# A change to a kernel

A Trainium2 kernel in Tile for eight cores. Each change is traced through the code before it is run; then its result is given, and at the end why.

## The inputs

From the reference program:

~~~python
kernel_name = 'mk_prb_d1_jaxref_r4_78d7f6'
_drawn_inputs = setup_float32
def setup_float32(seed: int=0):
    np.random.seed(seed)
    _w = jnp.asarray
    def _L0_attn_setup():
        import jax, jax.numpy as jnp
        import numpy as np
        D_MODEL = 256
        D_STATE = 16
        D_CONV = 4
        EXPAND = 2
        D_INNER = D_MODEL * EXPAND
        B_SZ = 2
        SEQ = 1024
        key = jax.random.key(0)
        ks = jax.random.split(key, 11)
        rn = lambda i, shape, scale=1.0: jax.random.normal(ks[i], shape, jnp.float32) * scale
        return {'x': rn(0, (B_SZ, SEQ, D_MODEL)), 'W_in': rn(1, (D_MODEL, D_INNER), D_MODEL ** (-0.5)), 'b_in': rn(2, (D_INNER,), 0.01), 'conv_w': rn(3, (D_INNER, 1, D_CONV), 0.1), 'conv_b': rn(4, (D_INNER,), 0.01), 'A': rn(5, (D_STATE, D_STATE), 0.1), 'Bp': rn(6, (D_STATE,)), 'Cp': rn(7, (D_STATE,)), 'Dp': rn(8, (1,)), 'W_out': rn(9, (D_INNER, D_MODEL), D_INNER ** (-0.5)), 'b_out': rn(10, (D_MODEL,), 0.01)}
    _L0_attn_in = _L0_attn_setup()
    def _L0_ffn_setup():
        import jax, jax.numpy as jnp
        import numpy as np
        NUM_HEADS = 16
        TOP_K = 2
        key = jax.random.key(0)
        ks = jax.random.split(key, 5)
        B, S, D, E = (4, 512, 256, 8)
        scale = 0.02
        return {'x': jax.random.normal(ks[0], (B, S, D), dtype=jnp.float32), 'W_qkv': jax.random.normal(ks[1], (D, 3 * D), dtype=jnp.float32) * scale, 'b_qkv': jnp.zeros((3 * D,), dtype=jnp.float32), 'W_gate': jax.random.normal(ks[2], (D, E), dtype=jnp.float32) * scale, 'b_gate': jnp.zeros((E,), dtype=jnp.float32), 'W_experts': jax.random.normal(ks[3], (E, D, D), dtype=jnp.float32) * scale, 'b_experts': jnp.zeros((E, D), dtype=jnp.float32)}
    _L0_ffn_in = _L0_ffn_setup()
    _d = {'L0_attn_x': _L0_attn_in['x'], 'L0_attn_W_in': _L0_attn_in['W_in'], 'L0_attn_b_in': _L0_attn_in['b_in'], 'L0_attn_conv_w': _L0_attn_in['conv_w'], 'L0_attn_conv_b': _L0_attn_in['conv_b'], 'L0_attn_A': _L0_attn_in['A'], 'L0_attn_Bp': _L0_attn_in['Bp'], 'L0_attn_Cp': _L0_attn_in['Cp'], 'L0_attn_Dp': _L0_attn_in['Dp'], 'L0_attn_W_out': _L0_attn_in['W_out'], 'L0_attn_b_out': _L0_attn_in['b_out'], 'L0_ffn_W_qkv': _L0_ffn_in['W_qkv'], 'L0_ffn_b_qkv': _L0_ffn_in['b_qkv'], 'L0_ffn_W_gate': _L0_ffn_in['W_gate'], 'L0_ffn_b_gate': _L0_ffn_in['b_gate'], 'L0_ffn_W_experts': _L0_ffn_in['W_experts'], 'L0_ffn_b_experts': _L0_ffn_in['b_experts']}
    _x0 = _d['L0_attn_x']
    _d['L0_attn_x'] = jax.random.normal(jax.random.fold_in(jax.random.key(0), 1), (8, 512, 256), dtype=_x0.dtype)
    del _x0
    return _d
def setup_float32(seed=0):
    import zlib
    import numpy as np
    out = dict(_drawn_inputs(seed))
    spreads = {'L0_ffn_b_qkv': (0.0, 0.1),
     'L0_ffn_b_gate': (0.0, 0.273),
     'L0_ffn_b_experts': (0.0, 0.361)}
    factors = {'L0_attn_b_in': 8.0, 'L0_attn_b_out': 6.082, 'L0_ffn_W_qkv': 4.433}
    for name, (base, spread) in spreads.items():
        noise = np.random.default_rng([zlib.crc32(name.encode()), seed]).standard_normal(out[name].shape)
        drawn = base * np.exp(spread * noise) if base else spread * noise
        out[name] = jnp.asarray(drawn.astype(out[name].dtype))
    for name, factor in factors.items():
        out[name] = (out[name] * factor).astype(out[name].dtype)
    return out
def setup_inputs():
    return {k: jnp.asarray(v).astype(jnp.bfloat16) for k, v in setup_float32(0).items()}
~~~

## The kernel

This version passes the check below.

~~~python
import concourse.bass as bass
import concourse.tile as tile
from concourse import mybir
from concourse.libnrt import PhysicalAddress, get_dma_mask_from_physical, logical_to_physical_core_id
BF = mybir.dt.bfloat16
F32 = mybir.dt.float32
ALU = mybir.AluOpType
AF = mybir.ActivationFunctionType
AX = mybir.AxisListType
ENG = mybir.EngineType
ALL = ("core_a", "core_b", "hbm")
def input_shard_spec():
    return {"L0_attn_x": (ALL, None, None)}
def kernel(tc: tile.TileContext, ins: dict, outs: list) -> None:
    nc = tc.nc
    with (
        tc.sbuf_pool(name="const", bufs=1) as cp,
        tc.sbuf_pool(name="work", bufs=2) as wp,
        tc.sbuf_pool(name="pt", bufs=64) as ptp,
        tc.psum_pool(name="sc", bufs=5) as scp,
        tc.psum_pool(name="mm", bufs=1) as mmp,
    ):
        with tc.manual_schedule(engines={ENG.PE, ENG.Activation, ENG.DVE, ENG.Pool, ENG.SP}):
            o_sb, every = _body(tc, nc, ins, cp, wp, ptp, scp, mmp)
            _gather(tc, nc, outs[0], o_sb, every)
def _gather(tc, nc, out, o_sb, every):
    ts = bass.ts
    with tc.collective(replica_groups=[list(range(8))], shared_outs=[e[:] for e in every], sems=4) as cc:
        for arm in tc.SwitchCoreId([ENG.Pool, ENG.SP], n=128):
            rank = arm.logical % 8
            base = arm.logical - rank
            dst = PhysicalAddress.from_phys(logical_to_physical_core_id(base))
            if rank == 0:
                cc.wait_entry_barrier(synchronizes=[e[:] for e in every])
                total = 0
                for r in range(1, 8):
                    m = get_dma_mask_from_physical(logical_to_physical_core_id(base + r), dst.phys)
                    total += bin(m).count("1")
                for s in range(4):
                    nc.sync.dma_start(out=out[0, ts(s, 128), :], in_=o_sb[s][:])
                    cc.wait_inc(cc.sems[s], total, acquire=[every[s][:]])
                    nc.sync.dma_start(out=out[1:8, ts(s, 128), :].rearrange("r p d -> p r d"), in_=every[s][:])
            else:
                mask = get_dma_mask_from_physical(int(arm) % 128, dst.phys)
                for s in range(4):
                    cc.remote_dma(every[s][:, rank - 1, :], o_sb[s][:], remote_sem=cc.sems[s],
                                  pid=dst.pnc, routing_id=dst.rid, dma_engine_mask=mask)
GUARD = 65536.0
POOL_CONV = (0,)
class _Stage:
    def __init__(self, name, engs, fn, deps, alloc, free, prio, bonus, lag):
        self.name, self.engs, self.fn, self.deps = name, engs, fn, deps
        self.alloc, self.free, self.prio, self.bonus, self.lag = alloc, free, prio, bonus, lag
    def run(self):
        self.fn(self.eng, self.bank)
def _order(stages, clock, banks, filler=None):
    clock, banks = dict(clock), dict(banks)
    lat = 0.12
    done, order, todo = {}, [], list(stages)
    holder = {h: b for b, h in banks.items() if isinstance(h, str)}
    while todo:
        best = None
        for t in todo:
            if any(d not in done for d in t.deps):
                continue
            bank, ready = None, 0.0
            if t.alloc:
                free = [(at, b) for b, at in banks.items() if not isinstance(at, str)]
                if not free:
                    continue
                ready, bank = min(free)
            for eng, cost in t.engs.items():
                at = max([clock[eng], ready] + [done[d][0] + (lat if done[d][1] != eng else 0.06) for d in t.deps])
                key = (at - t.bonus + (cost if len(t.engs) > 1 else 0.0) * 0.5, t.prio)
                if at <= clock[eng] + t.bonus:
                    key = (clock[eng], t.prio)
                if best is None or key < best[0]:
                    best = (key, t, eng, cost, at, bank)
        _, t, eng, cost, at, bank = best
        if eng == "PE" and at - clock["PE"] > 0.35:
            idle = [b for b, when in banks.items() if not isinstance(when, str) and when <= clock["PE"]]
            if idle:
                keep = _Stage("warm", {"PE": 0.0}, filler, (), None, None, 0, 0, 0)
                n = int((at - clock["PE"] - 0.1) / 0.24)
                keep.eng, keep.bank, keep.at = n, idle[0], clock["PE"]
                order.append(keep)
                banks[idle[0]] = clock["PE"] + 0.24 * n
                if t.alloc and bank == idle[0]:
                    at = max(at, banks[bank])
        t.eng, t.bank = eng, bank
        end = at + cost
        clock[eng] = end
        done[t.name] = (end + t.lag, eng)
        if t.alloc:
            holder[t.alloc] = bank
            banks[bank] = t.alloc
        if t.free:
            banks[holder.pop(t.free)] = end + lat
        t.at = at
        order.append(t)
        todo.remove(t)
    return order
def _body(tc, nc, ins, cp, wp, ptp, scp, mmp):
    ts = bass.ts
    V, P, S, T = nc.vector, nc.gpsimd, nc.scalar, nc.tensor
    kp = nc.dram_tensor("kp_scratch", [1, 640], BF)
    cd = nc.dram_tensor("c_scratch", [32, 128], BF)
    x = ins["L0_attn_x"]
    x_sb = cp.tile([128, 4, 256], BF, name="x_sb")
    xv = x[0, :, :].rearrange("(s p) d -> p s d", p=128)
    nc.sync.dma_start(out=x_sb[:, 0:2, :], in_=xv[:, 0:2, :])
    nc.scalar.dma_start(out=x_sb[:, 2:4, :], in_=xv[:, 2:4, :])
    a_bf = cp.tile([16, 32], BF, name="a_bf")
    A = ins["L0_attn_A"]
    wqkv = cp.tile([128, 2, 768], BF, name="wqkv")
    wv = ins["L0_ffn_W_qkv"][:, :].rearrange("(c p) n -> p c n", p=128)
    nc.sync.dma_start(out=wqkv[:, :, 0:512], in_=wv[:, :, 0:512])
    bq_bf = cp.tile([128, 6], BF, name="bq_bf")
    nc.sync.dma_start(out=bq_bf[:], in_=ins["L0_ffn_b_qkv"][:].rearrange("(c p) -> p c", p=128))
    nc.sync.dma_start(out=a_bf[:, 0:16], in_=A[:, :])
    nc.sync.dma_start(out=a_bf[:, 16:32], in_=A[:, :].rearrange("i j -> j i"))
    bc_bf = cp.tile([16, 2], BF, name="bc_bf")
    nc.sync.dma_start(out=bc_bf[:, 0:1], in_=ins["L0_attn_Bp"][:].unsqueeze(1))
    nc.sync.dma_start(out=bc_bf[:, 1:2], in_=ins["L0_attn_Cp"][:].unsqueeze(1))
    nc.sync.dma_start(out=wqkv[:, :, 512:768], in_=wv[:, :, 512:768])
    wones = cp.tile([128, 512], BF, name="wones")
    V.memset(wones[:], 1.0)
    ones = wones[:, 0:128]
    dum = cp.tile([128, 1], F32, name="dum")
    V.memset(dum[:], 0.0)
    zk = cp.tile([1, 128], BF, name="zk")
    V.memset(zk[:], 0.0)
    eps = cp.tile([128, 1], F32, name="eps")
    V.memset(eps[:], 1e-5)
    S.activation(out=dum[:], in_=dum[:], func=AF.Sqrt)
    ident = cp.tile([128, 128], BF, name="ident")
    P.affine_select(out=ident[:], in_=ones, pattern=[[-1, 128]], base=0, channel_multiplier=1,
                    compare_op=ALU.is_equal, fill=0.0)
    wg = cp.tile([128, 2, 8], BF, name="wg")
    P.dma_start(out=wg[:], in_=ins["L0_ffn_W_gate"][:, :].rearrange("(c p) n -> p c n", p=128))
    bg = cp.tile([128, 8], BF, name="bg")
    P.dma_start(out=bg[:], in_=ins["L0_ffn_b_gate"][:].unsqueeze(0).broadcast_to([128, 8]))
    ones_f = cp.tile([128, 4, 2], F32, name="ones_f")
    P.memset(ones_f[:], 1.0)
    blk = cp.tile([128, 4, 2], F32, name="blk")
    P.affine_select(out=blk[:], in_=ones_f[:], pattern=[[-32, 4], [-16, 2]], base=0, channel_multiplier=1,
                    compare_op=ALU.is_ge, fill=0.0)
    P.affine_select(out=blk[:], in_=blk[:], pattern=[[32, 4], [16, 2]], base=15, channel_multiplier=-1,
                    compare_op=ALU.is_ge, fill=0.0)
    vext = cp.tile([128, 4, 16, 17], BF, name="vext")
    P.memset(vext[:, :, :, 16:17], 1.0)
    S0 = cp.tile([16, 32], F32, name="S0")
    X = cp.tile([16, 16], F32, name="Xall")
    Y = cp.tile([16, 32], F32, name="Yall")
    P.tensor_copy(out=X[:, 0:1], in_=bc_bf[:, 0:1])
    P.tensor_copy(out=Y[:, 0:1], in_=bc_bf[:, 1:2])
    nc.sync.dma_start(out=kp[0:1, 0:128], in_=zk[:])
    d_bf = cp.tile([1, 1], BF, name="d_bf")
    nc.sync.dma_start(out=d_bf[:], in_=ins["L0_attn_Dp"][:].unsqueeze(1))
    cw_bf = cp.tile([128, 4, 4], BF, name="cw_bf")
    nc.sync.dma_start(out=cw_bf[:], in_=ins["L0_attn_conv_w"][:, 0, :].rearrange("(c p) j -> p c j", p=128))
    cb_bf = cp.tile([128, 4, 2], BF, name="cb_bf")
    nc.sync.dma_start(out=cb_bf[:, :, 0], in_=ins["L0_attn_conv_b"][:].rearrange("(c p) -> p c", p=128))
    nc.sync.dma_start(out=cb_bf[:, :, 1], in_=ins["L0_attn_b_in"][:].rearrange("(c p) -> p c", p=128))
    win = cp.tile([128, 2, 512], BF, name="win")
    nc.sync.dma_start(out=win[:], in_=ins["L0_attn_W_in"][:, :].rearrange("(c p) n -> p c n", p=128))
    wex = cp.tile([128, 8, 2, 256], BF, name="wex")
    for e2 in range(2):
        nc.sync.dma_start(out=wex[:, ts(e2, 4), :, :],
                          in_=ins["L0_ffn_W_experts"][ts(e2, 4), :, :].rearrange("e (c p) n -> p e c n", p=128))
    wout = cp.tile([128, 4, 256], BF, name="wout")
    def general(shape, dt=F32, bank=0):
        return mmp.tile(shape, dt, name=f"b{bank}", tag=f"b{bank}")
    warm = general([128, 512], bank=2)
    def dummy(n):
        for _ in range(n):
            T.matmul(warm[:, 0:256], lhsT=ones, rhs=wones[:, 0:256], start=True, stop=True)
    dummy(18)
    st6 = cp.tile([128, 4, 6], F32, name="st6")
    mv = cp.tile([128, 4, 2], F32, name="mv")
    rstd = cp.tile([128, 4], F32, name="rstd")
    xn = cp.tile([128, 4, 256], BF, name="xn")
    xnT = cp.tile([128, 2, 512], BF, name="xnT")
    for h in range(2):
        for s in (2 * h, 2 * h + 1):
            V.bn_stats(out=st6[:, s, :], in_=x_sb[:, s, :])
        for s in (2 * h, 2 * h + 1):
            V.bn_aggr(out=mv[:, s, :], in_=st6[:, s, :])
        S.activation(out=rstd[:, ts(h, 2)], in_=mv[:, ts(h, 2), 1], func=AF.Sqrt, bias=eps[:])
    mk = cp.tile([128, 2], F32, name="mk")
    bq = cp.tile([128, 6], F32, name="bq")
    nmr = cp.tile([128, 4], F32, name="nmr")
    for h in range(2):
        V.reciprocal(out=rstd[:, ts(h, 2)], in_=rstd[:, ts(h, 2)])
        s = 2 * h + 1
        V.scalar_tensor_tensor(out=nmr[:, s:s + 1], in0=mv[:, s, 0:1], scalar=-1.0, in1=rstd[:, s:s + 1],
                               op0=ALU.mult, op1=ALU.mult)
        S.activation(out=xn[:, s, :], in_=x_sb[:, s, :], func=AF.Identity, bias=nmr[:, s:s + 1],
                     scale=rstd[:, s:s + 1])
        s = 2 * h
        V.tensor_scalar(out=xn[:, s, :], in0=x_sb[:, s, :], scalar1=mv[:, s, 0:1], scalar2=rstd[:, s:s + 1],
                        op0=ALU.subtract, op1=ALU.mult)
        if h == 0:
            V.tensor_reduce(out=mk[:], in_=blk[:].rearrange("p g e -> p e g"), axis=AX.X, op=ALU.add)
    V.tensor_copy(out=bq[:], in_=bq_bf[:])
    S.activation(out=dum[:], in_=dum[:], func=AF.Exp)
    for h in range(2):
        tp = scp.tile([128, 2, 2, 128], BF, name="tp", tag="sc")
        for si in range(2):
            for c in range(2):
                T.transpose(out=tp[:, c, si, :], in_=xn[:, h * 2 + si, ts(c, 128)], identity=ident[:])
        dummy(2 - h)
        V.tensor_copy(out=xnT[:, :, ts(h, 256)], in_=tp[:].rearrange("p c s t -> p c (s t)"))
    qT2 = cp.tile([128, 2, 512], BF, name="qT2")
    kT2 = cp.tile([128, 2, 2, 512], BF, name="kT2")
    qT = [qT2[:, m, :] for m in range(2)]
    kT = [[kT2[:, m, e, :] for e in range(2)] for m in range(2)]
    qk_ps = {}
    def qk_mm(m, w, bank):
        qk_ps[m, w] = general([128, 512], bank=bank)
        qk_cols(m, w, 0, 512)
    def qk_cols(m, w, lo, hi):
        for c in range(2):
            T.matmul(qk_ps[m, w][:, lo:hi], lhsT=wqkv[:, c, w * 256 + m * 128:w * 256 + (m + 1) * 128],
                     rhs=xnT[:, c, lo:hi], start=(c == 0), stop=(c == 1))
    def bias_evac(eng, out, ps, bias):
        if eng == "ACT":
            S.activation(out=out, in_=ps, func=AF.Identity, bias=bias)
        else:
            V.tensor_scalar(out=out, in0=ps, scalar1=bias, scalar2=None, op0=ALU.add)
    def q_evac(m, eng):
        bias_evac(eng, qT[m], qk_ps[m, 0][:], bq[:, m:m + 1])
    def k_evac(m, e):
        V.tensor_scalar(out=kT[m][e], in0=qk_ps[m, 1][:], scalar1=bq[:, 2 + m:3 + m],
                        scalar2=mk[:, e:e + 1], op0=ALU.add, op1=ALU.mult)
    st = {"S": S0}
    stages = []
    def add(name, eng, cost, fn, deps=(), alloc=None, free=None, prio=50, bonus=0.0, lag=0.0):
        stages.append(_Stage(name, eng if isinstance(eng, dict) else {eng: cost}, fn, tuple(deps), alloc, free, prio,
                             bonus, lag))
    t_att = cp.tile([128, 4, 256], F32, name="t_att")
    units, accs, live = {}, {}, {}
    pts = cp.tile([128, 64, 4, 128], BF, name="pts")
    def scores(k):
        s, m, e = k // 4, (k // 2) % 2, k % 2
        for r in range(4):
            units[k, r] = scp.tile([128, 4, 128], F32, name="s_ps", tag="sc")
        for kt in range(4):
            for r in range(4):
                T.matmul(units[k, r][:, kt, :], lhsT=kT[m][e][32 * r:32 * r + 32, ts(kt, 128)],
                         rhs=qT[m][32 * r:32 * r + 32, ts(s, 128)], start=True, stop=True)
    def exps(k, r):
        S.activation(out=pts[:, 4 * k + r, :, :], in_=units.pop((k, r))[:], func=AF.Exp, scale=0.25)
        live["pts"] = 4 * k + r + 1
    def pv(i, e, bank):
        m = i % 2
        if e == 0:
            accs[i] = general([128, 8, 17], bank=bank)
        acc = accs[i]
        for r in range(4):
            hl = 2 * r + e
            for kt in range(4):
                T.matmul(acc[:, hl, :], lhsT=pts[:, 8 * i + 4 * e + r, kt, :], rhs=vext[:, kt, m * 8 + hl, :],
                         start=(kt == 0), stop=(kt == 3))
    def norm(i):
        s, m = i // 2, i % 2
        acc = accs.pop(i)
        live["n"] = i + 1
        rc = wp.tile([128, 8], F32, name="rc")
        V.reciprocal(out=rc[:], in_=acc[:, :, 16])
        V.tensor_tensor(out=t_att[:, s, ts(m, 128)].rearrange("p (h d) -> p h d", d=16),
                        in0=acc[:, :, 0:16], in1=rc[:].unsqueeze(2).to_broadcast([128, 8, 16]), op=ALU.mult)
    add("q0mm", "PE", 0.4, lambda e, b: qk_cols(0, 0, 128, 512), ["S0"], prio=5)
    add("q0", {"ACT": 0.45, "DVE": 0.5}, 0, lambda e, b: bias_evac(e, qT[0][:, 128:512], qk_ps[0, 0][:, 128:512], bq[:, 0:1]),
        ["q0mm"], free="q0", prio=12)
    add("cwb", "DVE", 0.15, lambda e, b: (V.tensor_copy(out=cb[:], in_=cb_bf[:]), V.tensor_copy(out=cw[:], in_=cw_bf[:])), prio=13)
    add("tanhA", "ACT", 0.12, lambda e, b: S.activation(out=S0[:], in_=a_bf[:], func=AF.Tanh), prio=0)
    add("k01", "DVE", 0.72, lambda e, b: k_evac(0, 1), free="k0", prio=5)
    add("q1mm", "PE", 0.55, lambda e, b: qk_mm(1, 0, b), alloc="q1", prio=10)
    add("k1mm", "PE", 0.55, lambda e, b: qk_mm(1, 1, b), alloc="k1", prio=10)
    add("q1", {"ACT": 0.57, "DVE": 0.66}, 0, lambda e, b: q_evac(1, e), ["q1mm"], free="q1", prio=10)
    add("k10", "DVE", 0.72, lambda e, b: k_evac(1, 0), ["k1mm"], prio=10)
    add("k11", "DVE", 0.72, lambda e, b: k_evac(1, 1), ["k1mm", "k10"], free="k1", prio=20)
    for k in range(16):
        kk = ("", "k01", "k10", "k11")[k % 4]
        deps = [kk] if kk else []
        if (k // 2) % 2:
            deps.append("q1")
        elif k >= 4:
            deps.append("q0")
        if k:
            deps.append(f"E{k - 1}.2")
        if k == 0:
            deps.append("start")
        add(f"S{k}", "PE", 0.48, lambda e, b, k=k: scores(k), deps, prio=0, bonus=0.3)
        for r in range(4):
            add(f"E{k}.{r}", "ACT", 0.478, lambda e, b, k=k, r=r: exps(k, r), [f"S{k}"], prio=2, bonus=0.1)
    for i in range(7):
        add(f"P{i}", "PE", 0.87, lambda e, b, i=i: (pv(i, 0, b), pv(i, 1, b)), ["V0", "V1", f"E{2 * i + 1}.3"],
            alloc=f"acc{i}", prio=31)
        add(f"N{i}", "DVE", 0.35, lambda e, b, i=i: norm(i), [f"P{i}"], free=f"acc{i}", prio=8)
    add("P7.0", "PE", 0.43, lambda e, b: pv(7, 0, b), ["E14.3", "P6"], alloc="acc7", prio=3)
    add("P7.1", "PE", 0.43, lambda e, b: pv(7, 1, b), ["E15.3", "P7.0"], prio=3)
    add("N7", "DVE", 0.35, lambda e, b: norm(7), ["P7.1"], free="acc7", prio=1)
    sq = cp.tile([128, 4, 512], BF, name="sq")
    wsel = cp.tile([128, 4, 4, 8], BF, name="wsel")
    id32 = cp.tile([32, 32], F32, name="id32")
    nm = cp.tile([32, 1], F32, name="nm")
    nrow = cp.tile([1, 32], F32, name="nrow")
    safe = cp.tile([1, 1], mybir.dt.int32, name="safe")
    res = cp.tile([128, 4, 256], F32, name="res")
    P.memset(wsel[:], 0.0)
    for j in range(4):
        P.tensor_copy(out=wsel[:, j, j, :], in_=blk[:].rearrange("p g e -> p (g e)"))
    P.memset(id32[:], 1.0)
    P.affine_select(out=id32[:], in_=id32[:], pattern=[[-1, 32]], base=0, channel_multiplier=1,
                    compare_op=ALU.is_equal, fill=0.0)
    def square(j, src):
        P.tensor_tensor(out=sq[:, j, :], in0=src, in1=src, op=ALU.mult)
    def norms(b):
        ps = st["nrm"] = general([32, 512], bank=b)
        for j in range(4):
            T.matmul(ps[:], lhsT=wsel[:, j, :, :].rearrange("p a g -> p (a g)"), rhs=sq[:, j, :],
                     start=(j == 0), stop=(j == 3))
    def norm_tr(b):
        st["nt"] = general([1, 32], bank=b)
        T.matmul(st["nt"][:], lhsT=nm[:], rhs=id32[:], start=True, stop=True)
    def flag():
        V.tensor_copy(out=nrow[:], in_=st["nt"][:])
        V.tensor_tensor(out=nrow[:, 0:16], in0=nrow[:, 0:16], in1=nrow[:, 16:32], op=ALU.mult)
        V.tensor_reduce(out=nrow[:, 0:1], in_=nrow[:, 0:16], axis=AX.X, op=ALU.max)
        V.tensor_scalar(out=safe[:], in0=nrow[:, 0:1], scalar1=GUARD, scalar2=None, op0=ALU.is_le)
    def guard(b):
        ok = nc.values_load(safe[:], min_val=0, max_val=1)
        with tc.If(ok == 0):
            with tc.For_i(0, 2) as m, tc.For_i(0, 4) as s:
                for e in range(2):
                    for r in range(4):
                        hl = 2 * r + e
                        ps = general([128, 512], bank=b)
                        kh = wp.tile([128, 512], BF, name="kh")
                        V.tensor_scalar(out=kh[:], in0=kT2[:, bass.ds(m, 1), e, :].rearrange("p a t -> p (a t)"),
                                        scalar1=blk[:, r, e:e + 1], scalar2=None, op0=ALU.mult)
                        T.matmul(ps[:], lhsT=qT2[:, bass.ds(m, 1), bass.ds(s * 128, 128)].rearrange("p a t -> p (a t)"),
                                 rhs=kh[:], start=True, stop=True)
                        mx = wp.tile([128, 1], F32, name="mx")
                        V.tensor_reduce(out=mx[:], in_=ps[:], axis=AX.X, op=ALU.max)
                        V.tensor_scalar(out=mx[:], in0=mx[:], scalar1=-0.25, scalar2=None, op0=ALU.mult)
                        pe = wp.tile([128, 512], BF, name="pe")
                        S.activation(out=pe[:], in_=ps[:], func=AF.Exp, scale=0.25, bias=mx[:])
                        tp = general([128, 4, 128], BF, bank=b)
                        for kt in range(4):
                            T.transpose(out=tp[:, kt, :], in_=pe[:, ts(kt, 128)], identity=ident[:])
                        pT = wp.tile([128, 4, 128], BF, name="pT")
                        V.tensor_copy(out=pT[:], in_=tp[:])
                        ac = general([128, 17], bank=b)
                        for kt in range(4):
                            T.matmul(ac[:], lhsT=pT[:, kt, :],
                                     rhs=vext[:, kt, bass.ds(m * 8 + hl, 1), :].rearrange("p a d -> p (a d)"),
                                     start=(kt == 0), stop=(kt == 3))
                        rc = wp.tile([128, 1], F32, name="rc1")
                        V.reciprocal(out=rc[:], in_=ac[:, 16:17])
                        dst = res[:, bass.ds(s, 1), bass.ds(m * 128 + hl * 16, 16)].rearrange("p a d -> p (a d)")
                        V.scalar_tensor_tensor(out=dst, in0=ac[:, 0:16], scalar=rc[:], in1=dst, op0=ALU.mult, op1=ALU.add)
            V.memset(qT2[:], 0.0)
            V.memset(vext[:, :, :, 0:16], 0.0)
            V.memset(pts[:, 0:live["pts"], :, :], 1.0)
            for ps in units.values():
                V.memset(ps[:], 0.0)
            for ps in accs.values():
                V.memset(ps[:, :, 0:16], 0.0)
                V.memset(ps[:, :, 16:17], 1.0)
            for i in range(live.get("n", 0)):
                V.memset(t_att[:, i // 2, ts(i % 2, 128)], 0.0)
    add("res", "POOL", 1.6, lambda e, b: P.tensor_copy(out=res[:], in_=x_sb[:]), prio=9)
    add("sq0", "POOL", 1.1, lambda e, b: square(0, qT[0]), ["q0"], prio=7)
    add("sq1", "POOL", 1.1, lambda e, b: square(1, qT[1]), ["q1"], prio=7)
    for m in range(2):
        add(f"sk{m}a", "POOL", 1.1, lambda e, b, m=m: P.tensor_tensor(
            out=sq[:, 2 + m, :], in0=kT[m][0], in1=kT[m][1], op=ALU.add), [("k01", "k11")[m]], prio=7)
        add(f"sk{m}b", "POOL", 1.1, lambda e, b, m=m: square(2 + m, sq[:, 2 + m, :]), [f"sk{m}a"], prio=7)
    add("nrm", "PE", 1.05, lambda e, b: norms(b), ["sq0", "sq1", "sk0b", "sk1b"], alloc="nrm", prio=3)
    add("nmx", "DVE", 0.6, lambda e, b: V.tensor_reduce(out=nm[:], in_=st["nrm"][0:32, :], axis=AX.X, op=ALU.max),
        ["nrm"], free="nrm", prio=3)
    add("ntr", "PE", 0.15, lambda e, b: norm_tr(b), ["nmx"], alloc="ntr", prio=3)
    add("flag", "DVE", 0.75, lambda e, b: flag(), ["ntr"], free="ntr", prio=3, lag=1.3)
    add("guard", "PE", 0.5, lambda e, b: guard(b), ["flag", "V0", "V1", "k11", "q1", "res"], alloc="guard", prio=1)
    add("guard_", "PE", 0.0, lambda e, b: None, ["guard"], free="guard", prio=1)
    cbc = cp.tile([128, 8, 512], BF, name="cbc")
    xc = [[cp.tile([128, 2, 256], BF, name=f"xc{h}{e}") for e in range(8)] for h in range(2)]
    g = cp.tile([128, 4, 8], F32, name="g")
    gm = cp.tile([128, 4, 8], F32, name="gm")
    gi = cp.tile([128, 4, 8], mybir.dt.uint32, name="gi")
    gf = cp.tile([128, 4, 2], F32, name="gf")
    ge = cp.tile([128, 4, 8], F32, name="ge")
    sel = cp.tile([128, 4, 2, 8], F32, name="sel")
    gs = cp.tile([128, 4], F32, name="gs")
    cmb = cp.tile([128, 8, 4], BF, name="cmb")
    io_i = cp.tile([128, 8], mybir.dt.int32, name="io_i")
    io_f = cp.tile([128, 8], F32, name="io_f")
    P.iota(io_i[:], pattern=[[1, 8]], base=0, channel_multiplier=0)
    P.tensor_copy(out=io_f[:], in_=io_i[:])
    def gate_mm(b):
        lg = st["lg"] = general([128, 4, 8], bank=b)
        for s in range(4):
            for c in range(2):
                T.matmul(lg[:, s, :], lhsT=xnT[:, c, ts(s, 128)], rhs=wg[:, c, :], start=(c == 0), stop=(c == 1))
    def gate_max():
        V.tensor_tensor(out=g[:], in0=st["lg"][:], in1=bg[:].unsqueeze(1).to_broadcast([128, 4, 8]), op=ALU.add)
        for s in range(4):
            V.max(out=gm[:, s, :], in_=g[:, s, :])
        V.tensor_tensor(out=ge[:], in0=g[:], in1=gm[:, :, 0:1].to_broadcast([128, 4, 8]), op=ALU.subtract)
    def gate_top2():
        for s in range(4):
            V.max_index(out=gi[:, s, :], in_max=gm[:, s, :], in_values=g[:, s, :])
        V.tensor_copy(out=gf[:], in_=gi[:, :, 0:2])
        V.tensor_tensor(out=sel[:], in0=gf[:].unsqueeze(3).to_broadcast([128, 4, 2, 8]),
                        in1=io_f[:].unsqueeze(1).unsqueeze(1).to_broadcast([128, 4, 2, 8]), op=ALU.is_equal)
        V.tensor_tensor(out=sel[:, :, 0, :], in0=sel[:, :, 0, :], in1=sel[:, :, 1, :], op=ALU.add)
    def gate_comb():
        V.tensor_reduce(out=gs[:], in_=ge[:], axis=AX.X, op=ALU.add)
        V.reciprocal(out=gs[:], in_=gs[:])
        V.tensor_tensor(out=ge[:], in0=ge[:], in1=gs[:].unsqueeze(2).to_broadcast([128, 4, 8]), op=ALU.mult)
        V.tensor_tensor(out=cmb[:].rearrange("p e s -> p s e"), in0=ge[:], in1=sel[:, :, 0, :], op=ALU.mult)
    def c_tr(b):
        cps = st["cps"] = general([32, 128], BF, bank=b)
        T.transpose(out=cps[:], in_=cmb[:].rearrange("p e s -> p (e s)"), identity=ident[:])
    def c_out():
        csb = cp.tile([32, 128], BF, name="csb")
        V.tensor_copy(out=csb[:], in_=st["cps"][:])
        nc.sync.dma_start(out=cd[:, :], in_=csb[:])
        for h in range(2):
            nc.sync.dma_start(out=cbc[:, :, ts(h, 256)],
                              in_=cd[:, :].rearrange("(e h s) t -> e h (s t)", e=8, h=2)[:, h, :].unsqueeze(0)
                              .broadcast_to([128, 8, 256]))
        nc.sync.dma_start(out=cT[0:8, :], in_=cd[:, :].rearrange("(e s) t -> e (s t)", e=8))
        nc.sync.dma_start(out=wout[:], in_=ins["L0_attn_W_out"][:, :].rearrange("(c p) n -> p c n", p=128))
    add("lg", "PE", 0.35, lambda e, b: gate_mm(b), alloc="lg", prio=6)
    add("gmax", "DVE", 0.75, lambda e, b: gate_max(), ["lg"], free="lg", prio=7)
    add("gexp", "ACT", 0.12, lambda e, b: S.activation(out=ge[:], in_=ge[:], func=AF.Exp), ["gmax"], prio=1)
    add("gtop", "DVE", 0.75, lambda e, b: gate_top2(), ["gmax"], prio=6)
    add("gcmb", "DVE", 0.6, lambda e, b: gate_comb(), ["gtop", "gexp"], prio=6)
    add("ctr", "PE", 0.15, lambda e, b: c_tr(b), ["gcmb"], alloc="cps", prio=4)
    add("cout", "DVE", 0.15, lambda e, b: c_out(), ["ctr"], free="cps", prio=4, lag=5.9)
    add("cbc1", "SP", 0.1, lambda e, b: None, ["cout"], lag=1.7)
    brow = cp.tile([128, 256], BF, name="brow")
    cT = cp.tile([128, 512], BF, name="cT")
    upad = cp.tile([128, 4, 520], BF, name="upad")
    P.memset(upad[:, :, 0:8], 0.0)
    P.memset(brow[:], 0.0)
    P.memset(cT[:], 0.0)
    P.memset(cT[0:32, :], 1.0)
    jrev = cp.tile([128, 128], BF, name="jrev")
    P.affine_select(out=jrev[:], in_=ones, pattern=[[1, 128]], base=-127, channel_multiplier=1,
                    compare_op=ALU.is_equal, fill=0.0)
    nc.sync.dma_start(out=brow[0:8, :], in_=ins["L0_ffn_b_experts"][:, :])
    nc.sync.dma_start(out=brow[8:9, :], in_=ins["L0_attn_b_out"][:].unsqueeze(0))
    nc.sync.dma_start(out=brow[9:10, :], in_=ins["L0_ffn_b_qkv"][512:768].unsqueeze(0))
    cw = cp.tile([128, 4, 4], F32, name="cw")
    cb = cp.tile([128, 4, 2], F32, name="cb")
    def v_mm(s2, b):
        ps = st["v", s2] = general([128, 2, 256], bank=b)
        for si in range(2):
            for c in range(2):
                T.matmul(ps[:, si, :], lhsT=xnT[:, c, ts(s2 * 2 + si, 128)], rhs=wqkv[:, c, 512:768],
                         start=(c == 0), stop=(c == 1))
    def copy(eng, out, in_):
        if eng == "ACT":
            S.copy(out=out, in_=in_)
        else:
            V.tensor_copy(out=out, in_=in_)
    def v_evac(s2, eng):
        copy(eng, vext[:, 2 * s2:2 * s2 + 2, :, 0:16], st["v", s2][:].rearrange("p s (h d) -> p s h d", d=16))
    for s2 in range(2):
        add(f"Vmm{s2}", "PE", 0.53, lambda e, b, s2=s2: v_mm(s2, b), alloc=f"V{s2}", prio=11)
        add(f"V{s2}", {"DVE": 0.6, "ACT": 0.55}, 0, lambda e, b, s2=s2: v_evac(s2, e), [f"Vmm{s2}"], free=f"V{s2}", prio=11)
    def chain_mm(step, b):
        ps = st["ch"] = general([16, 64], bank=b)
        PW, PT = st["S"][:, 0:16], st["S"][:, 16:32]
        if step < 8:
            T.matmul(ps[:, 0:16], lhsT=PT, rhs=PW, start=True, stop=True)
            T.matmul(ps[:, 16:32], lhsT=PW, rhs=PT, start=True, stop=True)
        n = 2 ** (step % 4) if step < 8 else 16
        if step < 4:
            T.matmul(ps[:, 32:32 + n], lhsT=PT, rhs=X[:, 0:n], start=True, stop=True)
        else:
            T.matmul(ps[:, 32:32 + n], lhsT=PW, rhs=Y[:, 0:n], start=True, stop=True)
    def chain_cp(step):
        ps = st["ch"]
        n = 2 ** (step % 4) if step < 8 else 16
        if step < 8:
            s2 = st["S"] = cp.tile([16, 32], F32, name=f"S{step + 1}")
            V.tensor_copy(out=s2[:], in_=ps[:, 0:32])
        dst = X if step < 4 else Y
        V.tensor_copy(out=dst[:, n:2 * n], in_=ps[:, 32:32 + n])
    def k_mm(b):
        st["kps"] = general([32, 16], bank=b)
        T.matmul(st["kps"][:], lhsT=Y[:], rhs=X[:], start=True, stop=True)
    def k_out():
        kf = cp.tile([32, 16], F32, name="kf")
        V.tensor_copy(out=kf[:], in_=st["kps"][:])
        V.tensor_tensor(out=kf[0:1, 0:1], in0=kf[0:1, 0:1], in1=d_bf[:], op=ALU.add)
        kb = cp.tile([32, 16], BF, name="kb")
        V.tensor_scalar(out=kb[:], in0=kf[:], scalar1=0.5, scalar2=None, op0=ALU.mult)
        nc.sync.dma_start(out=kp[0:1, 128:640].rearrange("a (j i) -> (a j) i", i=16), in_=kb[:])
        hk = st["hk"] = cp.tile([128, 512], BF, name="hk")
        src = kp[0:1, 0:512]
        nc.sync.dma_start(out=hk[:], in_=bass.AP(tensor=src.tensor, offset=1, ap=[[1, 128], [1, 512]]))
    for i in range(9):
        add(f"cm{i}", "PE", 0.16, lambda e, b, i=i: chain_mm(i, b), [f"cc{i - 1}"] if i else ["start", "tanhA"], alloc=f"ch{i}",
            prio=1, lag=0.1)
        add(f"cc{i}", "DVE", 0.17, lambda e, b, i=i: chain_cp(i), [f"cm{i}"], free=f"ch{i}", prio=1)
    add("km", "PE", 0.1, lambda e, b: k_mm(b), ["cc8"], alloc="km", prio=1, lag=0.1)
    add("ko", "DVE", 0.35, lambda e, b: k_out(), ["km"], free="km", prio=1, lag=5.2)
    G = cp.tile([128, 512], BF, name="G")
    def g_mm(b):
        st["g"] = general([128, 512], bank=b)
        T.matmul(st["g"][:], lhsT=jrev[:], rhs=st["hk"][:], start=True, stop=True)
    add("gm", "PE", 0.27, lambda e, b: g_mm(b), ["ko"], alloc="gm", prio=35)
    add("G", {"DVE": 0.6, "ACT": 0.5}, 0, lambda e, b: copy(e, G[:], st["g"][:]), ["gm"], free="gm", prio=12)
    yc = {}
    vc = [cp.tile([128, 512], BF, name=f"vc{c}") for c in range(4)]
    vn = cp.tile([128, 4, 512], BF, name="vn")
    yT = [cp.tile([128, 512], BF, name=f"yT{c}") for c in range(4)]
    def u_mm(c, b):
        ps = st["u", c] = general([128, 512], bank=b)
        for k in range(2):
            T.matmul(ps[:], lhsT=win[:, k, ts(c, 128)], rhs=xnT[:, k, :], start=(k == 0), stop=(k == 1))
    def conv_v(c, j):
        if j == 0:
            yc[c] = cp.tile([128, 512], F32, name=f"yconv{c}")
            V.tensor_scalar(out=yc[c][:], in0=upad[:, c, 5:517], scalar1=cw[:, c, 0:1], scalar2=cb[:, c, 0:1],
                            op0=ALU.mult, op1=ALU.add)
        else:
            V.scalar_tensor_tensor(out=yc[c][:] if j < 3 else vc[c][:], in0=upad[:, c, 5 + j:517 + j],
                                   scalar=cw[:, c, j:j + 1], in1=yc[c][:], op0=ALU.mult, op1=ALU.add)
    def conv_p(c, j):
        if j == 0:
            yc[c] = cp.tile([128, 512], F32, name=f"yconv{c}")
            P.tensor_scalar(out=yc[c][:], in0=upad[:, c, 5:517], scalar1=cw[:, c, 0:1], scalar2=cb[:, c, 0:1],
                            op0=ALU.mult, op1=ALU.add)
        else:
            t = wp.tile([128, 512], F32, name="tconv")
            P.tensor_scalar(out=t[:], in0=upad[:, c, 5 + j:517 + j], scalar1=cw[:, c, j:j + 1], scalar2=1.0,
                            op0=ALU.mult, op1=ALU.mult)
            P.tensor_tensor(out=yc[c][:] if j < 3 else vc[c][:], in0=t[:], in1=yc[c][:], op=ALU.add)
    def tr_mm(c, b):
        ps = st["t", c] = general([128, 4, 128], BF, bank=b)
        for a in range(4):
            T.transpose(out=ps[:, a, :], in_=vc[c][:, ts(a, 128)], identity=ident[:])
    def z_mm(c, b):
        ps = st["z", c] = general([128, 512], bank=b)
        for a in range(4):
            T.matmul(ps[:, 128 * a:512], lhsT=vn[:, a, ts(c, 128)], rhs=G[:, 0:512 - 128 * a],
                     start=(a == 0), stop=(a == 3), skip_group_check=True)
    def z_tanh(c):
        th = st["th", c] = wp.tile([128, 512], F32, name="th")
        S.activation(out=th[:], in_=st["z", c][:], func=AF.Tanh)
    for c in range(4):
        pool = c in POOL_CONV
        add(f"um{c}", "PE", 0.53, lambda e, b, c=c: u_mm(c, b), alloc=f"u{c}", prio=16 + c)
        add(f"u{c}", {"ACT": 0.62, "DVE": 0.66}, 0,
            lambda e, b, c=c: bias_evac(e, upad[:, c, 8:520], st["u", c][:], cb[:, c, 1:2]), [f"um{c}", "cwb"],
            free=f"u{c}", prio=16 + c)
        for j in range(4):
            deps = [f"u{c}"] if j == 0 else [f"cv{c}.{j - 1}"]
            if pool:
                add(f"cv{c}.{j}", "POOL", 0.75 if j == 0 else 2.0, lambda e, b, c=c, j=j: conv_p(c, j), deps, prio=10 + c)
            else:
                add(f"cv{c}.{j}", "DVE", 0.46 if j == 0 else 0.67, lambda e, b, c=c, j=j: conv_v(c, j), deps, prio=20 + c)
        add(f"tm{c}", "PE", 0.28, lambda e, b, c=c: tr_mm(c, b), [f"cv{c}.3"], alloc=f"t{c}", prio=32)
        add(f"t{c}", "DVE", 0.33, lambda e, b, c=c: V.tensor_copy(out=vn[:, :, ts(c, 128)], in_=st["t", c][:]),
            [f"tm{c}"], free=f"t{c}", prio=9)
        add(f"zm{c}", "PE", 0.66, lambda e, b, c=c: z_mm(c, b), [f"t{c}", "G"], alloc=f"z{c}", prio=34)
        add(f"th{c}", "ACT", 0.478, lambda e, b, c=c: z_tanh(c), [f"zm{c}"], prio=1)
        add(f"y{c}", "DVE", 0.6, lambda e, b, c=c: V.scalar_tensor_tensor(
            out=yT[c][:], in0=st["th", c][:], scalar=1.0, in1=st["z", c][:], op0=ALU.add, op1=ALU.mult), [f"th{c}"],
            free=f"z{c}", prio=9)
    base = [cp.tile([128, 256], F32, name=f"base{s}") for s in range(4)]
    o_sb = [cp.tile([128, 256], BF, name=f"o_sb{s}") for s in range(4)]
    every = [cp.tile([128, 7, 256], BF, name=f"every{s}") for s in range(4)]
    def moe_mul(h, e, eng):
        (V if eng == "DVE" else P).tensor_tensor(
            out=xc[h][e][:], in0=xnT[:, :, ts(h, 256)],
            in1=cbc[:, e, ts(h, 256)].unsqueeze(1).to_broadcast([128, 2, 256]), op=ALU.mult)
    def moe_mm(s, part, b):
        h, si = s // 2, s % 2
        fresh = part == 0 and s < 2
        if fresh:
            st["m", s] = general([128, 256], bank=b)
        ps = st["m", s]
        for e in range(4 * part, 4 * part + 4):
            for c in range(2):
                T.matmul(ps[:], lhsT=xc[h][e][:, c, ts(si, 128)], rhs=wex[:, e, c, :],
                         start=(fresh and e == 0 and c == 0), stop=False)
        if part == 1:
            T.matmul(ps[:], lhsT=cT[:, ts(s, 128)], rhs=brow[:], start=False, stop=True)
    def wout_mm(s, b):
        ps = st["m" if s >= 2 else "w", s] = general([128, 256], bank=b)
        for c in range(4):
            T.matmul(ps[:], lhsT=yT[c][:, ts(s, 128)], rhs=wout[:, c, :], start=(c == 0), stop=(c == 3 and s < 2))
    def accum(s, key, first):
        V.tensor_tensor(out=base[s][:], in0=st[key, s][:], in1=res[:, s, :] if first else base[s][:], op=ALU.add)
    def final(s, lo, hi):
        V.tensor_tensor(out=o_sb[s][:, lo:hi], in0=t_att[:, s, lo:hi], in1=base[s][:, lo:hi], op=ALU.add)
    for h in range(2):
        for e_ in range(8):
            add(f"x{h}.{e_}", {"DVE": 0.335} if h == 0 else {"POOL": 1.107}, 0,
                lambda e, b, h=h, e_=e_: moe_mul(h, e_, e), ["cbc1" if h else "cout"], prio=19 if h == 0 else 25)
    for s in range(4):
        h = s // 2
        wd = [f"y{c}" for c in range(4)]
        lo, hi = [f"x{h}.{i}" for i in range(4)], [f"x{h}.{i}" for i in range(4, 8)]
        add(f"W{s}", "PE", 0.53, lambda e, b, s=s: wout_mm(s, b), wd + ([f"B{s}"] if s < 2 else lo + hi),
            alloc=f"w{s}" if s < 2 else f"m{s}", prio=50 + s)
        add(f"M{s}.0", "PE", 1.05, lambda e, b, s=s: moe_mm(s, 0, b), lo + ([f"W{s}"] if s >= 2 else []),
            alloc=f"m{s}" if s < 2 else None, prio=60 + s if s < 2 else 49)
        add(f"M{s}.1", "PE", 1.18, lambda e, b, s=s: moe_mm(s, 1, b), [f"M{s}.0"] + hi, prio=33)
        add(f"B{s}", "DVE", 0.335, lambda e, b, s=s: accum(s, "m", True), [f"M{s}.1"], free=f"m{s}", prio=9)
        if s < 2:
            add(f"A{s}", "DVE", 0.335, lambda e, b, s=s: accum(s, "w", False), [f"W{s}", f"B{s}"], free=f"w{s}", prio=9)
        if s < 3:
            add(f"F{s}", "DVE", 0.335, lambda e, b, s=s: final(s, 0, 256),
                [f"A{s}" if s < 2 else f"B{s}", f"N{2 * s}", f"N{2 * s + 1}"], prio=14)
    add("F3a", "DVE", 0.2, lambda e, b: final(3, 0, 128), ["B3", "N6"], prio=14)
    add("F3", "DVE", 0.2, lambda e, b: final(3, 128, 256), ["B3", "N7"], prio=1)
    qk_ps[0, 1] = general([128, 512], bank=1)
    qk_ps[0, 0] = general([128, 512], bank=0)
    qk_cols(0, 1, 0, 256)
    qk_cols(0, 0, 0, 128)
    qk_cols(0, 1, 256, 512)
    bias_evac("DVE", qT[0][:, 0:128], qk_ps[0, 0][:, 0:128], bq[:, 0:1])
    k_evac(0, 0)
    add("start", "PE", 0.0, lambda e, b: None, prio=0, lag=0.1)
    def filler(n, bank):
        ps = general([128, 512], bank=bank)
        for _ in range(n):
            T.matmul(ps[:], lhsT=ones, rhs=wones[:], start=True, stop=True)
    for t in _order(stages, {"PE": 7.3, "ACT": 7.2, "DVE": 7.9, "POOL": 9.0, "SP": 9.0}, {0: "q0", 1: "k0", 2: 7.0}, filler):
        t.run()
    return o_sb, every
~~~

## The check

Each version is built for the chip and then run in the instruction-level simulator with its race detector on. The run must end, and the outputs must be finite and agree with the reference within bounds. A version can fail by a data race, a semaphore race, a deadlock, NaN or inf, wrong values, a read of memory that it has not written, or a refusal by the build. The simulator fills memory that was never written with NaN and refuses most reads of bytes that still belong to an earlier tile. Tile gives a tile its slot at its first write; tiles of one tag take their slots in the order in which the code first writes them, while other ready work may be reordered; a deadlock over slots is found when the kernel is built.

## Change 1, to the kernel above

~~~diff
--- before.py
+++ after.py
@@ -55,7 +55,8 @@
         self.fn(self.eng, self.bank)
 def _order(stages, clock, banks, filler=None):
     clock, banks = dict(clock), dict(banks)
-    lat = 0.12
+    lat = {"PE": 0.2, "ACT": 0.2, "DVE": 0.15, "POOL": 0.15, "SP": 0.0}
+    own = {"PE": 0.0, "ACT": 0.05, "DVE": 0.12, "POOL": 0.1, "SP": 0.0}
     done, order, todo = {}, [], list(stages)
     holder = {h: b for b, h in banks.items() if isinstance(h, str)}
     while todo:
@@ -70,7 +71,7 @@
                     continue
                 ready, bank = min(free)
             for eng, cost in t.engs.items():
-                at = max([clock[eng], ready] + [done[d][0] + (lat if done[d][1] != eng else 0.06) for d in t.deps])
+                at = max([clock[eng], ready] + [done[d][0] + (lat[done[d][1]] if done[d][1] != eng else own[eng]) for d in t.deps])
                 key = (at - t.bonus + (cost if len(t.engs) > 1 else 0.0) * 0.5, t.prio)
                 if at <= clock[eng] + t.bonus:
                     key = (clock[eng], t.prio)
@@ -95,7 +96,7 @@
             holder[t.alloc] = bank
             banks[bank] = t.alloc
         if t.free:
-            banks[holder.pop(t.free)] = end + lat
+            banks[holder.pop(t.free)] = end + lat[eng]
         t.at = at
         order.append(t)
         todo.remove(t)
@@ -203,6 +204,8 @@
         if h == 0:
             V.tensor_reduce(out=mk[:], in_=blk[:].rearrange("p g e -> p e g"), axis=AX.X, op=ALU.add)
     V.tensor_copy(out=bq[:], in_=bq_bf[:])
+    mb = cp.tile([128, 1], F32, name="mb")
+    V.tensor_tensor(out=mb[:], in0=bq[:, 2:3], in1=mk[:, 0:1], op=ALU.mult)
     S.activation(out=dum[:], in_=dum[:], func=AF.Exp)
     for h in range(2):
         tp = scp.tile([128, 2, 2, 128], BF, name="tp", tag="sc")
@@ -274,7 +277,6 @@
     add("q0", {"ACT": 0.45, "DVE": 0.5}, 0, lambda e, b: bias_evac(e, qT[0][:, 128:512], qk_ps[0, 0][:, 128:512], bq[:, 0:1]),
         ["q0mm"], free="q0", prio=12)
     add("cwb", "DVE", 0.15, lambda e, b: (V.tensor_copy(out=cb[:], in_=cb_bf[:]), V.tensor_copy(out=cw[:], in_=cw_bf[:])), prio=13)
-    add("tanhA", "ACT", 0.12, lambda e, b: S.activation(out=S0[:], in_=a_bf[:], func=AF.Tanh), prio=0)
     add("k01", "DVE", 0.72, lambda e, b: k_evac(0, 1), free="k0", prio=5)
     add("q1mm", "PE", 0.55, lambda e, b: qk_mm(1, 0, b), alloc="q1", prio=10)
     add("k1mm", "PE", 0.55, lambda e, b: qk_mm(1, 1, b), alloc="k1", prio=10)
@@ -298,10 +300,10 @@
     for i in range(7):
         add(f"P{i}", "PE", 0.87, lambda e, b, i=i: (pv(i, 0, b), pv(i, 1, b)), ["V0", "V1", f"E{2 * i + 1}.3"],
             alloc=f"acc{i}", prio=31)
-        add(f"N{i}", "DVE", 0.35, lambda e, b, i=i: norm(i), [f"P{i}"], free=f"acc{i}", prio=8)
+        add(f"N{i}", "DVE", 0.45, lambda e, b, i=i: norm(i), [f"P{i}"], free=f"acc{i}", prio=8)
     add("P7.0", "PE", 0.43, lambda e, b: pv(7, 0, b), ["E14.3", "P6"], alloc="acc7", prio=3)
     add("P7.1", "PE", 0.43, lambda e, b: pv(7, 1, b), ["E15.3", "P7.0"], prio=3)
-    add("N7", "DVE", 0.35, lambda e, b: norm(7), ["P7.1"], free="acc7", prio=1)
+    add("N7", "DVE", 0.45, lambda e, b: norm(7), ["P7.1"], free="acc7", prio=1)
     sq = cp.tile([128, 4, 512], BF, name="sq")
     wsel = cp.tile([128, 4, 4, 8], BF, name="wsel")
     id32 = cp.tile([32, 32], F32, name="id32")
@@ -413,15 +415,18 @@
     def gate_top2():
         for s in range(4):
             V.max_index(out=gi[:, s, :], in_max=gm[:, s, :], in_values=g[:, s, :])
-        V.tensor_copy(out=gf[:], in_=gi[:, :, 0:2])
-        V.tensor_tensor(out=sel[:], in0=gf[:].unsqueeze(3).to_broadcast([128, 4, 2, 8]),
+    def gate_sel():
+        P.tensor_copy(out=gf[:], in_=gi[:, :, 0:2])
+        P.tensor_tensor(out=sel[:], in0=gf[:].unsqueeze(3).to_broadcast([128, 4, 2, 8]),
                         in1=io_f[:].unsqueeze(1).unsqueeze(1).to_broadcast([128, 4, 2, 8]), op=ALU.is_equal)
-        V.tensor_tensor(out=sel[:, :, 0, :], in0=sel[:, :, 0, :], in1=sel[:, :, 1, :], op=ALU.add)
-    def gate_comb():
+        P.tensor_tensor(out=sel[:, :, 0, :], in0=sel[:, :, 0, :], in1=sel[:, :, 1, :], op=ALU.add)
+    def gate_sum():
         V.tensor_reduce(out=gs[:], in_=ge[:], axis=AX.X, op=ALU.add)
         V.reciprocal(out=gs[:], in_=gs[:])
-        V.tensor_tensor(out=ge[:], in0=ge[:], in1=gs[:].unsqueeze(2).to_broadcast([128, 4, 8]), op=ALU.mult)
-        V.tensor_tensor(out=cmb[:].rearrange("p e s -> p s e"), in0=ge[:], in1=sel[:, :, 0, :], op=ALU.mult)
+    def gate_comb():
+        P.tensor_tensor(out=ge[:], in0=ge[:], in1=sel[:, :, 0, :], op=ALU.mult)
+        P.tensor_tensor(out=cmb[:].rearrange("p e s -> p s e"), in0=ge[:],
+                        in1=gs[:].unsqueeze(2).to_broadcast([128, 4, 8]), op=ALU.mult)
     def c_tr(b):
         cps = st["cps"] = general([32, 128], BF, bank=b)
         T.transpose(out=cps[:], in_=cmb[:].rearrange("p e s -> p (e s)"), identity=ident[:])
@@ -438,10 +443,12 @@
     add("lg", "PE", 0.35, lambda e, b: gate_mm(b), alloc="lg", prio=6)
     add("gmax", "DVE", 0.75, lambda e, b: gate_max(), ["lg"], free="lg", prio=7)
     add("gexp", "ACT", 0.12, lambda e, b: S.activation(out=ge[:], in_=ge[:], func=AF.Exp), ["gmax"], prio=1)
-    add("gtop", "DVE", 0.75, lambda e, b: gate_top2(), ["gmax"], prio=6)
-    add("gcmb", "DVE", 0.6, lambda e, b: gate_comb(), ["gtop", "gexp"], prio=6)
+    add("gtop", "DVE", 0.33, lambda e, b: gate_top2(), ["gmax"], prio=6)
+    add("gsel", "POOL", 0.6, lambda e, b: gate_sel(), ["gtop"], prio=1)
+    add("gsum", "DVE", 0.33, lambda e, b: gate_sum(), ["gexp"], prio=6)
+    add("gcmb", "POOL", 0.4, lambda e, b: gate_comb(), ["gsel", "gsum"], prio=1)
     add("ctr", "PE", 0.15, lambda e, b: c_tr(b), ["gcmb"], alloc="cps", prio=4)
-    add("cout", "DVE", 0.15, lambda e, b: c_out(), ["ctr"], free="cps", prio=4, lag=5.9)
+    add("cout", "DVE", 0.15, lambda e, b: c_out(), ["ctr"], free="cps", prio=4, lag=5.7)
     add("cbc1", "SP", 0.1, lambda e, b: None, ["cout"], lag=1.7)
     brow = cp.tile([128, 256], BF, name="brow")
     cT = cp.tile([128, 512], BF, name="cT")
@@ -485,14 +492,14 @@
             T.matmul(ps[:, 32:32 + n], lhsT=PT, rhs=X[:, 0:n], start=True, stop=True)
         else:
             T.matmul(ps[:, 32:32 + n], lhsT=PW, rhs=Y[:, 0:n], start=True, stop=True)
-    def chain_cp(step):
+    def chain_cp(step, eng):
         ps = st["ch"]
         n = 2 ** (step % 4) if step < 8 else 16
         if step < 8:
             s2 = st["S"] = cp.tile([16, 32], F32, name=f"S{step + 1}")
-            V.tensor_copy(out=s2[:], in_=ps[:, 0:32])
+            copy(eng, s2[:], ps[:, 0:32])
         dst = X if step < 4 else Y
-        V.tensor_copy(out=dst[:, n:2 * n], in_=ps[:, 32:32 + n])
+        copy(eng, dst[:, n:2 * n], ps[:, 32:32 + n])
     def k_mm(b):
         st["kps"] = general([32, 16], bank=b)
         T.matmul(st["kps"][:], lhsT=Y[:], rhs=X[:], start=True, stop=True)
@@ -507,11 +514,11 @@
         src = kp[0:1, 0:512]
         nc.sync.dma_start(out=hk[:], in_=bass.AP(tensor=src.tensor, offset=1, ap=[[1, 128], [1, 512]]))
     for i in range(9):
-        add(f"cm{i}", "PE", 0.16, lambda e, b, i=i: chain_mm(i, b), [f"cc{i - 1}"] if i else ["start", "tanhA"], alloc=f"ch{i}",
-            prio=1, lag=0.1)
-        add(f"cc{i}", "DVE", 0.17, lambda e, b, i=i: chain_cp(i), [f"cm{i}"], free=f"ch{i}", prio=1)
+        add(f"cm{i}", "PE", 0.25, lambda e, b, i=i: chain_mm(i, b), [f"cc{i - 1}"] if i else ["start"], alloc=f"ch{i}",
+            prio=1)
+        add(f"cc{i}", {"DVE": 0.18, "ACT": 0.14}, 0, lambda e, b, i=i: chain_cp(i, e), [f"cm{i}"], free=f"ch{i}", prio=1)
     add("km", "PE", 0.1, lambda e, b: k_mm(b), ["cc8"], alloc="km", prio=1, lag=0.1)
-    add("ko", "DVE", 0.35, lambda e, b: k_out(), ["km"], free="km", prio=1, lag=5.2)
+    add("ko", "DVE", 0.5, lambda e, b: k_out(), ["km"], free="km", prio=1, lag=4.5)
     G = cp.tile([128, 512], BF, name="G")
     def g_mm(b):
         st["g"] = general([128, 512], bank=b)
@@ -630,12 +637,13 @@
     qk_cols(0, 0, 0, 128)
     qk_cols(0, 1, 256, 512)
     bias_evac("DVE", qT[0][:, 0:128], qk_ps[0, 0][:, 0:128], bq[:, 0:1])
-    k_evac(0, 0)
+    S.activation(out=kT[0][0], in_=qk_ps[0, 1][:], func=AF.Identity, bias=mb[:], scale=mk[:, 0:1])
+    S.activation(out=S0[:], in_=a_bf[:], func=AF.Tanh)
     add("start", "PE", 0.0, lambda e, b: None, prio=0, lag=0.1)
     def filler(n, bank):
         ps = general([128, 512], bank=bank)
         for _ in range(n):
             T.matmul(ps[:], lhsT=ones, rhs=wones[:], start=True, stop=True)
-    for t in _order(stages, {"PE": 7.3, "ACT": 7.2, "DVE": 7.9, "POOL": 9.0, "SP": 9.0}, {0: "q0", 1: "k0", 2: 7.0}, filler):
+    for t in _order(stages, {"PE": 7.9, "ACT": 7.95, "DVE": 7.15, "POOL": 9.0, "SP": 9.0}, {0: "q0", 1: "k0", 2: 7.0}, filler):
         t.run()
     return o_sb, every
~~~

### Trace

1. Hunks in order.
   - `_order`: the scalar `lat` becomes a dict by producer engine, and `own` gives the same-engine gap. Both feed `at` and the bank release time, so emission order and bank choice may change (tags b0, b1, b2).
   - `mb` [128,1] F32 is new, made on the Vector engine from `bq[:, 2:3]` and `mk[:, 0:1]`.
   - Stage `tanhA` goes; the Tanh into `S0` moves to just before the stage list.
   - `N{i}` and `N7` cost numbers change.
   - The gate is split: `gate_sel` and `gate_comb` go to Pool, `gate_sum` stays on the Vector engine. Buffers are `gi`, `gf`, `sel`, `ge`, `gs`, `cmb`.
   - `cout` and `ko` lags change, and so does the `ko` cost.
   - `chain_cp` takes an engine, DVE or ACT, for bank `ch{i}` into `S{i+1}`, `X`, `Y`. `cm` cost, lag and deps change.
   - `k_evac(0, 0)` becomes an ACT Identity on bank b1 into `kT[0][0]`. Start clocks change.

2. Dict keys. `lat[done[d][1]]`, `own[eng]` and `lat[eng]` are indexed by names in `t.engs`: PE, ACT, DVE, POOL, SP. Both dicts hold all five. The filler stage stores a number in `keep.eng`, but it is never put in `done` and frees nothing. `lat` has no other use in `_order`. No key error.

3. Can a new order leave a bank tile in use after its successor is written? `holder.pop(t.free)` makes a bank numeric only when the freeing stage is appended, and an alloc takes only a numeric bank. So in the emitted list every last reader precedes the next `general` of that tag, whatever the costs. First trip: b0 belongs to `q0`, b1 to `k0`, b2 is free at 7.0, so `cm0` takes b2 and `cc0` frees it. Middle trip: `P3` takes a bank, `N3` returns it. Last: `W3` takes m3 and `B3` frees it after both M3 parts. The filler takes a bank from `idle`, which excludes string entries, and is emitted before `t`; if `t` uses that bank its tile follows. This closes on the list order itself.

4. Can the greedy search stall with three held banks, leaving `best` as None? That would need a freeing chain that itself needs an alloc. `ch{i}` needs only `cc{i}`; `k1` needs k10 and k11; `lg` needs gmax; `u` needs `cwb`; `z` needs th and y; `acc` needs N. `m0` needs x0.4 to x0.7, whose only dep `cout` is done before `M0.0` can start. `w0` is allocated after `B0`. `acc7` waits for E15.3, whose S and E chain allocates no general bank, and q1 and k11 are long done by then. `guard` is freed by `guard_` alone. New `gsel`, `gsum` and `gcmb` hold nothing, since `gmax` has already freed lg. No stall.

5. Score slots: `S{k}` depends on `E{k - 1}.2`, so at most one old tile plus four new ones are live, five of bufs=5. Unchanged by the clocks. For `th` (bufs=2), could th2 be emitted before y0? To find both `th` slots held, that needs three z banks held with y0 delayed. `zm` costs 0.66 on PE, so th2 becomes ready about 1.3 after th0 starts if the zm run back to back, while y0 is ready at 0.478+0.2 and has prio 9 on DVE, behind any ready item of a lower prio number. The margin is gone if DVE has more than about 0.6 of such work. Even then y0 needs only th0 and z0, neither behind th2 on ACT; a cycle would need a DVE item ahead of y0 that waits on ACT work after th2. This is possible in form but not shown by the lines.

6. `mb`: `bq` is written by the `V.tensor_copy` just above, and `mk` by the reduce inside the loop at h == 0. Both are earlier writers of the same names. Operands are F32 SBUF columns starting at partition 0. The following Vector instruction needs a wait for the same-engine read, which the dependency tracker inserts. Closed.

7. The ACT evacuation. Old: `(ps + bq) * mk`. New: `mk*ps + mb`, with mb = bq*mk. With mk 0 or 1 both give ps+bq or 0. The Trainium skill's ScalarE page gives func(scale*in + bias), with scale and bias as per-partition pointers, and allows PSUM input. `k01` on the Vector engine reads bank b1 too: do the ACT read and the DVE read collide? The PSUM page counts read against read as a collision. Both reads are of one tile, `qk_ps[0, 1]`, and same-bank accesses by two engines within a tensor are serialized by the tracker. `S0` scores read `kT[0][0]` after this line in code, so the RAW wait is inserted without a stage dep.

8. Tanh: `S.activation(out=S0[:], in_=a_bf[:], func=AF.Tanh)` comes in code before any `cm0`, whose first matmul reads both halves of `st["S"]`. Dropping the `tanhA` dep removes only an ordering inside the cost model. `a_bf` comes from two early DMAs. Tanh and Exp share a table set, and where another set is active the compiler places a load before the activation. Closed.

9. Chain on two engines. Step 0: n=1, copies `ps[:, 0:32]` to S1 and `ps[:, 32:33]` to X[:,1:2]. Step 4: n=1, Y[:,1:2]. Step 7: n=8, Y[:,8:16]. Step 8: n=16, only Y[:,16:32] from ps columns 32 to 47, and cm8 wrote only those. Both copies of a step use one engine, so the bank has one reader engine. `copy` is defined above `chain_cp`, takes "ACT" as `S.copy`, else Vector. `st["S"]` and `st["ch"]` are replaced serially because cm(i+1) depends on cc(i). FP32 in and out, so no precision is lost.

10. Gate on Pool. Is any Pool operand in PSUM? `gi`, `gf`, `sel`, `io_f`, `ge`, `gs`, `cmb` are all `cp` SBUF tiles; PSUM `lg` is read only by `gate_max` on the Vector engine. `gf` gets uint32 indices 0 to 7, exact in fp32. Pool already does broadcast `tensor_tensor` in `moe_mul`. The is_equal form on Pool is not ruled out by the Trainium skill's GPSIMD page, which does not list compare ops, so a small doubt stays.

11. Is `ge` changed before the sum? `gcmb` depends on `gsum`, and gsum on `gexp`, so code order is exp, reduce, reciprocal, then `ge*sel`, then `*gs` into `cmb`. The product equals the old one with factors swapped. The sum still covers all eight experts. `gsel` precedes `gcmb`, and sel slot 0 already holds the merged mask. `ctr` follows gcmb. Each Pool core reads the 16 partitions it wrote, and the tracker adds the waits.

12. Guard placement may move. Its memsets follow `live`, `units` and `accs` at emission time, so they touch only written tiles. With q, k spread near 1.4 to 1.5 the norm product stays well under GUARD, so the branch is skipped. `every` and the gather semaphores are untouched, and `o_sb` still closes with F stages.

13. Forecast: no fault found. The riskiest new access is the ACT read of bank b1 beside k01's Vector read; it closes by sharing one tile, `qk_ps[0, 1][:]`. What remains is the Pool is_equal form and the reordered `th` slots, both small. The version is expected to pass.

Verdict before the run: it passes the check (chance of passing: 88 in 100).

### Result

The version was refused by the build.

~~~text
AssertionError: tensor_tensor on nc.gpsimd: is_equal with in0 dt.float32, in1 dt.float32 and out dt.float32 has no Pool-engine datapath: with a floating-point out the Pool engine runs only pow, or add, subtract and mult on floating-point inputs (neuron-cc: NCC_IBIR766 "the Pool engine only supports pow/add/subtract/mult for float TensorTensor", or NCC_IXCG966 / NCC_IXCG083 when in0 is a 32- or 64-bit integer); use nc.vector.tensor_tensor
~~~

## Trying a fix

Step 10 only doubted this form, and its verdict still expected a pass. The message says that `is_equal` with `in0`, `in1` and `out` all float32 has no Pool datapath: with a floating-point output, Pool runs pow, add, subtract and mult only. In `gate_sel`, `P.tensor_tensor(out=sel[:], ...)` compares `gf` with `io_f` into `sel`, and all three are F32. Change 1 moved that line from `V` to `P`. As a `tensor_tensor`, the comparison needs the Vector engine, which ran the same line before. The copy into `gf` and the merge of `sel` can stay on Pool. The other Pool `tensor_tensor` calls in `gate_sel`, `gate_comb`, `square`, `conv_p` and `moe_mul` are adds or products. `affine_select` is another instruction, and its uses here passed before.

~~~diff
--- before.py
+++ after.py
@@ -418,5 +418,5 @@
     def gate_sel():
         P.tensor_copy(out=gf[:], in_=gi[:, :, 0:2])
-        P.tensor_tensor(out=sel[:], in0=gf[:].unsqueeze(3).to_broadcast([128, 4, 2, 8]),
+        V.tensor_tensor(out=sel[:], in0=gf[:].unsqueeze(3).to_broadcast([128, 4, 2, 8]),
                         in1=io_f[:].unsqueeze(1).unsqueeze(1).to_broadcast([128, 4, 2, 8]), op=ALU.is_equal)
         P.tensor_tensor(out=sel[:, :, 0, :], in0=sel[:, :, 0, :], in1=sel[:, :, 1, :], op=ALU.add)
~~~

The comparison returns to the engine that accepted it, so this refusal should go. Two new crossings appear: the Vector engine waits for Pool's `gf`, and Pool's merge waits for `sel`. Tile tracks both, and each producer comes earlier in the code, so no cycle of waits forms. No tile or byte is added. What remains is a refusal that the first one hid, likeliest the Pool copy from uint32, or a fault in the reordered stages. Chance of passing: 87 in 100.

The patched version passed the check.

The run confirms that the refusal is gone and that no other Pool operation is refused, the uint32 copy included; nothing was run on a chip. The patch cures the fault. It gives up Pool for the compare alone, but leaves a Vector instruction inside `gsel`, which `_order` counts as Pool work, so the Vector engine's wait for `gf` is not modelled. The compare could instead stand in `gate_top2`, with the copy.

## Why change 1 failed

What decides is which ALU operations an engine's `tensor_tensor` takes for given dtypes. For Pool, the rule comes from the build's message. Before the change the engine protected the compare: it ran as `V.tensor_tensor` on the same buffers, with the same dtypes.

The trace in hindsight. Step 10 had the right line and let it go. It wrote that the is_equal form on Pool "is not ruled out" and kept "a small doubt". Step 13 then named the ACT read of bank b1 as the riskiest access, called the is_equal form small, and forecast a pass. The absence of a known rule was taken for legality.

The evidence offered, that Pool "already does broadcast `tensor_tensor` in `moe_mul`", covers `ALU.mult` only. The printed passing code gives Pool's `tensor_tensor` only mult and add, and gives Pool `is_equal` only inside `affine_select`. So no printed line supported the new pairing of operation and engine.

Step 5 is also loose: its `th` question ended as "not shown" instead of being closed. The patched version, which keeps those stages, shows no such failure in the build, where a deadlock over slots is found.

To carry over. When an elementwise operation moves from the Vector engine to Pool, check the ALU operation with its dtypes, not just that the operands are in SBUF: the message allows a `tensor_tensor` with a floating-point output on Pool only pow, or add, subtract and mult on floating-point inputs.
